# Vision transformer tower with two attention blocks and two mixture-of-experts layers

A Trainium2 kernel in raw Bass, and a series of changes to it. Each change is traced through the code, then its result is given.

The kernel pushes 512 tokens through two attention blocks, each followed by a layer of eight experts, in two halves of 256 tokens. The sync, tensor, scalar, vector and gpsimd queues each run their own program, and named semaphores carry every dependency between them. The interleaved stages are Python generators; `weave` and the `between` argument of `experts` decide, when the kernel is built, how the steps of one stage are interleaved with another stage or with the experts' `up` and `down` calls. The tensor queue writes products into PSUM banks and the scalar and vector queues read them out. The gpsimd queue computes the inverse square roots (`power`), finishes the token mixes and adds the experts' outputs into `acc`, while the sync queue moves the per-head linear systems of the second block through DRAM.

## The inputs

The reference program's inputs, by name, type and shape:

~~~text
x: float32 [32, 3, 64, 64]
L0_tok_W_proj: float32 [192, 768]
L0_tok_b_proj: float32 [192]
L0_tok_g_in: float32 [768]
L0_tok_g_out: float32 [192]
L0_attn_Wq: float32 [192, 192]
L0_attn_bq: float32 [192]
L0_attn_Wk: float32 [192, 192]
L0_attn_bk: float32 [192]
L0_attn_Wv: float32 [192, 192]
L0_attn_bv: float32 [192]
L0_attn_Aq: float32 [2, 192]
L0_attn_Bq: float32 [192, 2]
L0_attn_Ak: float32 [2, 192]
L0_attn_Bk: float32 [192, 2]
L0_attn_Av: float32 [2, 192]
L0_attn_Bv: float32 [192, 2]
L0_attn_Wo: float32 [192, 192]
L0_attn_bo: float32 [192]
L0_attn_Wg: float32 [8, 16]
L0_attn_bg: float32 [8]
L0_attn_gru_const: float32 [1, 12, 1, 1]
L0_attn_rel_embed: float32 [80, 12]
L0_ffn_ln_gamma: float32 [192]
L0_ffn_ln_beta: float32 [192]
L0_ffn_router_w: float32 [192, 8]
L0_ffn_w1: float32 [8, 192, 768]
L0_ffn_w2: float32 [8, 768, 192]
L1_attn_time_maa_x: float32 [1, 1, 192]
L1_attn_time_maa_w: float32 [1, 1, 192]
L1_attn_time_maa_k: float32 [1, 1, 192]
L1_attn_time_maa_v: float32 [1, 1, 192]
L1_attn_time_maa_r: float32 [1, 1, 192]
L1_attn_time_maa_g: float32 [1, 1, 192]
L1_attn_maa_w1: float32 [192, 160]
L1_attn_maa_w2: float32 [5, 32, 192]
L1_attn_time_decay: float32 [1, 1, 192]
L1_attn_decay_w1: float32 [192, 64]
L1_attn_decay_w2: float32 [64, 192]
L1_attn_lucid_temp: float32 [1, 12, 1, 1]
L1_attn_Wr: float32 [192, 192]
L1_attn_Wk: float32 [192, 192]
L1_attn_Wv: float32 [192, 192]
L1_attn_Wg: float32 [192, 192]
L1_attn_Wo: float32 [192, 192]
L1_attn_ln_w: float32 [192]
L1_attn_ln_b: float32 [192]
L1_ffn_gate_w: float32 [192, 8]
L1_ffn_gate_b: float32 [8]
L1_ffn_w1: float32 [8, 192, 768]
L1_ffn_b1: float32 [8, 768]
L1_ffn_w2: float32 [8, 768, 192]
L1_ffn_b2: float32 [8, 192]
~~~

## The kernel

This version passes the check below. Parts that the changes do not touch are left out, as marked.

~~~python
from contextlib import ExitStack
from itertools import chain, islice
import numpy as np
import concourse.bass as bass
from concourse import mybir
F32 = mybir.dt.float32
I32 = mybir.dt.int32
U32 = mybir.dt.uint32
ALU = mybir.AluOpType
ACT = mybir.ActivationFunctionType
AX = mybir.AxisListType
BATCH, T, D, HEADS, HD = 32, 16, 192, 12, 16
TOK = BATCH * T
TILES, HALVES = TOK // 128, 2
HT = TOK // HALVES
BLK = HT // 32
PATCH_DIM, PCH = 768, 6
NEXP, DFF, FCH = 8, 768, 6
D1 = D - 128
SYS = 96
WCOLS = DFF + DFF // 2 + FCH * D
MIX = 5
MIX_ORDER = (1, 2, 0, 3, 4)
RMS_EPS, LN_EPS, GN_EPS = 1e-5, 1e-5, 64e-5
MASKED = -1e30
ARENA = 6610
def _columns(*spec):
    at, out = 0, {}
    for name, width in spec:
        out[name] = (at, width)
        at += width
    return out, at
CONST, NCONST = _columns(
# ... lines 34 to 36 left out
ROW, NROW = _columns(
    ("b_proj", D), ("g_out", D), ("ln_gamma", D), ("ln_beta", D), ("ln_w", D), ("ln_b", D),
    ("gru", HEADS), ("lucid", HEADS), ("gate_b", NEXP), ("bg", 8))
TOKP, NTOKP = _columns(("w", PCH * D), ("gin", PCH))
# ... lines 41 to 45 left out
def vit_tower_kernel(nc, consts, rows, x_t, tok_pack, att0_pack, lora_pack, att1_pack, w_l0, w_l1,
                     p_dram, s_dram, out):
    ctx = ExitStack()
    with ctx:
        def sb(name, shape, dt=F32):
            return ctx.enter_context(nc.sbuf_tensor(name, shape, dt))
        def sem(name):
            return ctx.enter_context(nc.semaphore(name))
        bank = [ctx.enter_context(nc.psum_tensor(f"bank{i}", [128, 512], F32)) for i in range(8)]
# ... lines 55 to 76 left out
        def c(name, p=128):
            a, n = CONST[name]
            return con[0:p, a:a + n]
        def r(name):
            a, n = ROW[name]
            return row[:, a:a + n]
        def col(tile_, table, name, p=128):
            a, n = table[name]
            return tile_[0:p, a:a + n]
# ... lines 86 to 118 left out
        def expanded(n):
            half = scratch[:, n // 2, (n % 2) * 1536:(n % 2 + 1) * 1536]
            a = half[:, 0:1024].rearrange("p (b h k) -> p b h k", b=4, h=8)
            b = half[0:D1, 1024:1536].rearrange("p (b h k) -> p b h k", b=4, h=4)
            return a, b
# ... lines 124 to 152 left out
        PROD_AT = used[1]
# ... lines 154 to 204 left out
        S = {n: sem(n) for n in names}
# ... lines 206 to 211 left out
        def place(copy, dst, quadrants, done):
            src = vals[:].rearrange("p i (g j k) -> p i g j k", g=3, j=4)
            for j in quadrants:
                for b in range(4):
                    copy(dst[32 * j:32 * j + 32, b::4, :, j, :], src[32 * b:32 * b + 32, :, :, j, :]).then_inc(done, 1)
        def after_banks(s):
            return (bx, by, bz) if s else (bank[0], bank[1], bank[2])
        def run(*steps):
            for _ in chain(*steps):
                pass
        def weave(order, **steps):
            for name in order:
                next(steps[name], None)
            for rest in steps.values():
                for _ in rest:
                    pass
        def wait_slots(n):
            for _ in range(n):
                yield
        block = ctx.enter_context(nc.Block())
        def units(m):
            return (3 * (m + 1) + 1) // 2
        def bc(ap, axis, n):
            a = ap.unsqueeze(axis)
            shape = list(a.shape)
            shape[axis] = n
            return a.broadcast_to(shape)
        @block.sync
        def _(sp):
            sp.dma_start(tokp[:], tok_pack).then_inc(S["ld_tok"], 16)
            for ch in range(PCH):
                sp.dma_start(xt[:, ch, :], x_t[:, ch * TOK:(ch + 1) * TOK]).then_inc(ld_x[ch], 16)
            for e in range(NEXP):
                sp.dma_start(wexp[:, e, :], w_l0[e]).then_inc(ld_w[0][e], 16)
            for s in range(HALVES):
                for i in range(2):
                    sp.wait_ge(S["v_ready"], s + 1)
                    sp.wait_ge(S["p_mat"], 2 * s + i + 1)
                    sp.dma_start(p_dram[2 * s + i].rearrange("h p k -> p h k"), pv[:, i]).then_inc(S["st_p"], 16)
                sp.wait_ge(S["st_p"], 32 * (s + 1))
                for i in range(2):
                    src = p_dram[2 * s + i].rearrange("h (b t) k -> (h b) t k", t=T)
                    sp.dma_start(sysm[:, i], src).then_inc(S["ld_g"], 16)
                sp.wait_ge(S["solved"], s + 1)
                for i in range(2):
                    dst = s_dram[2 * s + i].rearrange("h (b t) k -> (h b) t k", t=T)
                    sp.dma_start(dst, sysm[:, i, :, T:]).then_inc(S["st_s"], 16)
                sp.wait_ge(S["st_s"], 32 * (s + 1))
                for i in range(2):
                    sp.dma_start(vals[:, i].rearrange("p (h k) -> p h k", h=HEADS),
                                 s_dram[2 * s + i].rearrange("h p k -> p h k")).then_inc(S["ld_s"], 16)
            for s in range(HALVES):
                sp.wait_ge(S["out_ready"], s + 1)
                for i in range(2):
                    t = 2 * s + i
                    sp.dma_start(out[t], pre[:, t, :]).then_inc(S["st_out"], 16)
            sp.wait_ge(S["st_out"], 16 * TILES)
        @block.tensor
        def _(pe):
# ... lines 271 to 310 left out
            def attention0(s):
# ... lines 312 to 371 left out
                yield
            def route(l, s):
                n = 2 * l + s
                pa, pb, pc = after_banks(1 if l == 0 else s)
                if l == 0:
                    pe.wait_ge(S["x_ready"], s + 1)
                else:
                    pe.wait_ge(S["h3_ready"], s + 1)
                if n == 0:
                    pe.wait_ge(S["ld_att1"], 16)
                transpose_half(xffn if l == 0 else h3, s, pb).then_inc(S["ff_tr"], 1)
                yield
                pe.wait_ge(S["ff_ft"], 3 * (n + 1))
                for i in range(2):
                    o = pc[:, i * NEXP:(i + 1) * NEXP]
                    mm(o, f0[1 + 2 * l][:, s, i * 128:(i + 1) * 128], router[l][:, 0, :], start=True, stop=False)
                    last = mm(o, f1[1 + 2 * l][0:D1, s, i * 128:(i + 1) * 128], router[l][0:D1, 1, :],
                              start=False, stop=True)
                last.then_inc(S["ff_lg"], 1)
                yield
                if l:
                    pe.wait_ge(S["gts_ready"], n + 1)
                    for i in range(2):
                        last = nc.tensor.transpose(pa[0:NEXP, i * 128:(i + 1) * 128], gts[:, 2 * s + i, :], c("ident"))
                    last.then_inc(S["gt_tr"], 1)
                    pe.wait_ge(S["gt_ev"], s + 1)
                    for i in range(2):
                        last = mm(pb[:, i * D:(i + 1) * D], gts_t[:, i, :], b2, start=True, stop=True)
                    last.then_inc(S["b2_mm"], 1)
# ... lines 401 to 418 left out
            def down(l, s, e):
# ... lines 420 to 428 left out
                last.then_inc(S["y_mm"], 1)
            def experts(l, s, between=()):
                pe.wait_ge(S["acc_init"], 2 * l + s + 1)
                between = iter(between)
                for e in range(NEXP):
                    up(l, s, e)
                    next(between, None)
                    if e:
                        down(l, s, e - 1)
                        next(between, None)
                down(l, s, NEXP - 1)
                for _ in between:
                    pass
# ... lines 442 to 529 left out
                for i, bk in enumerate((by, bx)):
                    pe.wait_ge(S["a_mix"], 2 * s + i + 1)
                    a = amix[:, i].rearrange("p h k -> p (h k)")
                    for g in range(3):
                        last = nc.tensor.transpose(bk[:, g * 128:(g + 1) * 128], a[:, g * 128:(g + 1) * 128], c("ident"))
                    last.then_inc(S["a1_at"], 1)
                    yield
            def pair_product(bk, left0, left1, slot):
                xa, xb = expanded(slot)
                for b in range(4):
                    o = bk[32 * b:32 * b + 32, :]
                    mm(o[:, 0:256], left0[:, 32 * b:32 * b + 32], xa[:, b].rearrange("p h k -> p (h k)"),
                       start=True, stop=True)
                    last = mm(o[:, 256:384], left1[:, 32 * b:32 * b + 32], xb[:, b].rearrange("p h k -> p (h k)"),
                              start=True, stop=True)
                return last
            def post1(s):
                pa, pb, pc = after_banks(s)
                pe.wait_ge(S["at_ready"], 2 * (s + 1))
                pe.wait_ge(S["x_placed"], 16 * (s + 1))
                for i in range(2):
                    for b in range(4):
                        n = 4 * i + b
                        for g in range(3):
                            last = mm(pc[32 * b:32 * b + 32, i * D + g * 64:i * D + (g + 1) * 64],
                                      atr[:, i, g, 32 * b:32 * b + 32], vx1[:, n, g].rearrange("p h k -> p (h k)"),
                                      start=True, stop=True)
                last.then_inc(S["a1_y"], 1)
                yield
                pe.wait_ge(S["gn_ready"], s + 1)
                transpose_half(gsq, 0, pa).then_inc(S["a1_ytr"], 1)
                yield
                pe.wait_ge(S["yt_ready"], 2 * (s + 1))
                for i in range(2):
                    o = pc[:, i * D:(i + 1) * D]
                    mm(o, ct0[:, i * 128:(i + 1) * 128], wo1[:, 0, :], start=True, stop=False)
                    last = mm(o, ct1[0:D1, i * 128:(i + 1) * 128], wo1[0:D1, 1, :], start=False, stop=True)
                last.then_inc(S["a1_wo"], 1)
                yield
            tokens()
            composites()
            run(attention0(0), route(0, 0))
            experts(0, 0, chain(attention0(1), wait_slots(1), route(0, 1)))
            experts(0, 1, pre1(0))
            second = pre1(1)
            weave("apapapapapap", a=chain(post1(0), route(1, 0)), p=islice(second, 6))
            experts(1, 0, chain(second, wait_slots(2), post1(1), route(1, 1)))
            experts(1, 1)
        @block.scalar
        def _(act):
            count = [0]
            def link(ins):
                count[0] += 1
                ins.then_inc(S["act_chain"], 1)
                act.wait_ge(S["act_chain"], count[0])
            f = nc.scalar.activation
            def loads():
                act.dma_start(con[:], consts).then_inc(S["ld_const"], 16)
                act.dma_start(row[:], rows.partition_broadcast(128)).then_inc(S["ld_row"], 16)
                act.dma_start(att0[:], att0_pack).then_inc(S["ld_att0"], 16)
                act.dma_start(lora[:], lora_pack).then_inc(S["ld_att0"], 16)
                act.dma_start(att1[:], att1_pack).then_inc(S["ld_att1"], 16)
            def tokens():
                for ch in range(PCH):
                    act.wait_ge(ld_x[ch], 16)
                    f(xsq[:, ch, :], xt[:, ch, :], ACT.Square).then_inc(S["xsq_ready"], 1)
                for t in range(TILES):
                    act.wait_ge(S["y_ready"], t + 1)
                    f(pre[:, t, :], h0[:, t, :], ACT.Square, accum_out=ss[:, 1, t:t + 1]).then_inc(S["y_sq2"], 1)
            def copy_ft(n, s, src, ready, got, inc, full=False):
                act.wait_ge(S[ready], got)
                f(f0[n][:, s, :], src[:, 0:HT], ACT.Copy).then_inc(S[inc], 1)
                f(f1[n][0:D1, s, :], src[0:D1, HT:2 * HT], ACT.Copy).then_inc(S[inc], 1)
                if full:
                    f(f1[n][D1:128, s, :], src[0:D1, HT:2 * HT], ACT.Copy).then_inc(S[inc], 1)
            def attention0(s):
                copy_ft(0, s, bx, "a0_tr", s + 1, "a0_ft")
                yield
                act.wait_ge(S["a0_q"], s + 1)
                f(q0, by[:, 0:HT], ACT.Copy).then_inc(S["q_ready"], 1)
                f(q1, by[0:D1, HT:], ACT.Copy).then_inc(S["q_ready"], 1)
                act.wait_ge(S["gate_in"], s + 1)
                f(vals[:].rearrange("p i k -> p (i k)"), bx[:, 0:2 * D], ACT.Copy).then_inc(S["v_out"], 1)
                g = gates0[:].rearrange("p i h a -> p (i h a)")
                f(g, g, ACT.Exp, scale=-1.0).then_inc(S["gate_exp"], 1)
                yield
                act.wait_ge(S["v_out"], s + 1)
                act.wait_ge(S["vx_zero"], 1)
                place(lambda o, x: f(o, x, ACT.Copy), vx, (0, 1), S["v_placed"])
                yield
                for i, bk in enumerate((bx, by)):
                    act.wait_ge(S["s_shift"], 2 * s + i + 1)
                    p = prob[:, i].rearrange("p h k -> p (h k)")
# ... lines 623 to 632 left out
                yield
            def route(l, s):
                n = 2 * l + s
                pa, pb, pc = after_banks(1 if l == 0 else s)
                copy_ft(1 + 2 * l, s, pb, "ff_tr", n + 1, "ff_ft", full=True)
                yield
                act.wait_ge(S["top_in"], n + 1)
                f(topd[:, :, 1:2], topd[:, :, 0:1], ACT.Exp).then_inc(S["top_exp"], 1)
                yield
                if l:
                    act.wait_ge(S["gt_tr"], s + 1)
                    f(gts_t[:].rearrange("p i k -> p (i k)"), pa[0:NEXP, 0:256], ACT.Copy).then_inc(S["gt_ev"], 1)
# ... lines 645 to 663 left out
            def down(l, s, e):
# ... lines 665 to 672 left out
                if l == 0 and s == 1:
                    act.dma_start(wexp[:, e, :], w_l1[e]).then_inc(ld_w[1][e], 16)
            def experts(l, s, between=()):
                act.wait_ge(S["gts_ready"], 2 * l + s + 1)
                between = iter(between)
                done = 0
                for e in range(NEXP):
                    while done < 3 * (e + 1) // 2:
                        up(l, s, done)
                        done += 1
                    next(between, None)
                    if e:
                        down(l, s, e - 1)
                        next(between, None)
                down(l, s, NEXP - 1)
                for _ in between:
                    pass
            def temperature():
                act.wait_ge(S["temp_in"], 1)
                link(f(temp[:, 1, :], temp[:, 0, :], ACT.Exp, scale=-1.0))
                f(temp[:, 2, :], temp[:, 1, :], ACT.Ln, bias=c("one")).then_inc(S["temp_out"], 1)
            def pre1(s):
                copy_ft(2, s, bx, "a1_tr", s + 1, "a1_ft")
                act.wait_ge(S["a1_dx"], s + 1)
                f(dx0[:], by[:, 0:HT], ACT.Copy).then_inc(S["a1_ft"], 1)
                f(dx1[:], by[0:D1, HT:], ACT.Copy).then_inc(S["a1_ft"], 1)
                yield
                act.wait_ge(S["a1_mt"], s + 1)
                f(mt0, bz[:, 0:HT], ACT.Tanh).then_inc(S["mt_ready"], 1)
                f(mt1, bz[0:32, HT:], ACT.Tanh).then_inc(S["mt_ready"], 1)
                yield
                yield
                yield
                act.wait_ge(S["a1_k"], s + 1)
                link(f(kt0, bz[:, 0:HT], ACT.Copy))
                link(f(kt1, bz[0:D1, HT:], ACT.Copy))
                f(ksq0, kt0, ACT.Square)
                f(ksq1, kt1, ACT.Square).then_inc(S["ksq_ready"], 1)
                yield
                act.wait_ge(S["a1_v"], s + 1)
                f(pv[:, :, :, T:], by[:, 0:2 * D].rearrange("p (i h k) -> p i h k", i=2, h=HEADS), ACT.Copy)\
                    .then_inc(S["v_ready"], 1)
                act.wait_ge(S["a1_n2"], s + 1)
                f(kn0, bx[:, 0:HT], ACT.Sqrt)
                f(kn1, bx[0:D1, HT:], ACT.Sqrt).then_inc(S["n2_ready"], 1)
                yield
                for i in range(2):
                    act.wait_ge(S["gram_in"], 2 * s + i + 1)
                    f(gram[s][i], gram[s][i], ACT.Exp).then_inc(S["gram_exp"], 1)
                yield
                act.wait_ge(S["a1_t1"], s + 1)
                f(t1[0:64, :], by[0:64, 0:HT], ACT.Tanh).then_inc(S["t1_ready"], 1)
                yield
                act.wait_ge(S["a1_w"], s + 1)
                f(ew.rearrange("p i k -> p (i k)"), by[:, 0:2 * D], ACT.Exp).then_inc(S["ew_ready"], 1)
                f(rt0, bz[:, 0:HT], ACT.Copy)
                f(rt1, bz[0:D1, HT:], ACT.Copy).then_inc(S["rk_ready"], 1)
                yield
                act.wait_ge(S["cs_ready"], s + 1)
                for kind, (d, sc) in enumerate(((0, 1.0), (1, -1.0), (0, -1.0), (1, 1.0))):
                    f(ex0[:, kind], cs0[:, :, d, :], ACT.Exp, scale=sc)
                    ins = f(ex1[:, kind], cs1[:, :, d, :], ACT.Exp, scale=sc)
                ins.then_inc(S["ex_ready"], 1)
                yield
                yield
                yield
                for i, bk in enumerate((by, bx)):
                    act.wait_ge(S["a1_at"], 2 * s + i + 1)
                    f(atr[:, i].rearrange("p g k -> p (g k)"), bk[:, 0:384], ACT.Copy).then_inc(S["at_ready"], 1)
                    yield
                act.wait_ge(S["g_raw"], s + 1)
                f(sg[:].rearrange("p i k -> p (i k)"), sg[:].rearrange("p i k -> p (i k)"), ACT.Silu)\
                    .then_inc(S["g_ready"], 1)
            def post1(s):
                pa, pb, pc = after_banks(s)
                act.wait_ge(S["ld_s"], 32 * (s + 1))
                place(lambda o, x: f(o, x, ACT.Copy), vx1, (0, 1), S["x_placed"])
                act.wait_ge(S["y_in"], s + 1)
                f(gsq[:].rearrange("p i k -> p (i k)"), pre[:, 2 * s:2 * s + 2, :].rearrange("p i k -> p (i k)"),
                  ACT.Square).then_inc(S["y_sq"], 1)
                yield
                act.wait_ge(S["a1_ytr"], s + 1)
                f(ct0[:], pa[:, 0:HT], ACT.Copy).then_inc(S["yt_ready"], 1)
                f(ct1[0:D1, :], pa[0:D1, HT:], ACT.Copy).then_inc(S["yt_ready"], 1)
                yield
                yield
            loads()
            tokens()
            temperature()
            run(attention0(0), route(0, 0))
            experts(0, 0, chain(attention0(1), wait_slots(2), route(0, 1)))
            experts(0, 1, pre1(0))
            second = pre1(1)
            weave("apapapapapap", a=chain(post1(0), route(1, 0)), p=islice(second, 6))
            experts(1, 0, chain(second, wait_slots(2), post1(1), route(1, 1)))
            experts(1, 1)
        @block.vector
        def _(dve):
            v = nc.vector
            count = [0]
            def link(ins):
                count[0] += 1
                ins.then_inc(S["dve_chain"], 1)
                dve.wait_ge(S["dve_chain"], count[0])
            def flat(ap):
                return ap.rearrange("p a b -> p (a b)")
            def inv_sqrt(name, n):
                q = order.index(name)
                dve.wait_ge(S["rstd_ready"], q + 1)
                return rstd[:, q % 2, 0:n]
            def ask(name, src, scale, eps):
                q = order.index(name)
                n = width.get(name, 2)
                v.tensor_scalar(var_in[:, q % 2, 0:n], src, scale, eps, ALU.mult, ALU.add).then_inc(S["var_ready"], 1)
            def layer_norm(name, s, src, dst, ready=None):
                for i in range(2):
                    link(v.bn_stats(stats[:, 2 * s + i, :], src[:, 2 * s + i, :]))
                    link(v.bn_aggr(mv[:, 2 * s + i, :], stats[:, 2 * s + i, :]))
                ask(name, mv[:, 2 * s:2 * s + 2, 1], 1.0, LN_EPS)
                rs = inv_sqrt(name, 2)
                for i in range(2):
                    ins = v.tensor_scalar(dst[:, 2 * s + i, :], src[:, 2 * s + i, :], mv[:, 2 * s + i, 0:1],
                                          rs[:, i:i + 1], ALU.subtract, ALU.mult)
                    if i == 1 and ready:
                        ins.then_inc(S[ready], 1)
                        dve.wait_ge(S[ready], s + 1)
                    else:
                        link(ins)
            def tokens():
                dve.wait_ge(S["ld_tok"], 16)
                v.tensor_tensor(wtok, wtok, bc(gin, 2, D), ALU.mult).then_inc(S["wtok_scaled"], 1)
                dve.wait_ge(S["tok_ss"], 1)
                ask("tok1", bank[4][:, 0:4], 1.0 / PATCH_DIM, RMS_EPS)
                rs = inv_sqrt("tok1", 4)
                dve.wait_ge(S["ld_row"], 16)
                dve.wait_ge(S["tok_y"], 1)
                for t in range(TILES):
                    v.scalar_tensor_tensor(h0[:, t, :], bank[t][:, 0:D], rs[:, t:t + 1],
                                           r("b_proj"), ALU.mult, ALU.add).then_inc(S["y_ready"], 1)
                dve.wait_ge(S["y_sq2"], TILES)
                ask("tok2", ss[:, 1, :], 1.0 / D, RMS_EPS)
# ... lines 814 to 851 left out
            def expand(slot, a, d):
                xa, xb = expanded(slot)
                v.tensor_tensor(xa, bc(a, 2, 8), bc(bc(c("head8"), 1, 4), 3, 32), ALU.mult)
                return v.tensor_tensor(xb, bc(d, 2, 4), bc(bc(c("head8", D1)[:, 0:4], 1, 4), 3, 32), ALU.mult)
            def blocks(tile_, i):
                return tile_[:, 128 * i:128 * i + 128].rearrange("p (b k) -> p b k", b=4)
            def attention0(s):
# ... lines 859 to 902 left out
                v.tensor_tensor(xffn[:, a, :], xffn[:, a, :], bc(r("ln_beta"), 1, 2), ALU.add)\
                    .then_inc(S["x_ready"], 1)
            def route(l, s):
                n = 2 * l + s
                pa, pb, pc = after_banks(1 if l == 0 else s)
                dve.wait_ge(S["ff_lg"], n + 1)
                src = pc[:, 0:2 * NEXP].rearrange("p (i k) -> p i k", i=2)
                if l == 0:
                    link(v.tensor_copy(lg[:], src))
                else:
                    link(v.tensor_tensor(lg[:], src, bc(r("gate_b"), 1, 2), ALU.add))
                for i in range(2):
                    link(v.max(top[:, i, :], lg[:, i, :]))
                    link(v.max_index(topi[:, i, :], top[:, i, :], lg[:, i, :]))
                v.tensor_tensor(topd[:, :, 0:1], top[:, :, 1:2], top[:, :, 0:1], ALU.subtract).then_inc(S["top_in"], 1)
                yield
                link(v.tensor_copy(topf[:], topi[:, :, 0:2]))
                dve.wait_ge(S["top_exp"], n + 1)
                link(v.tensor_scalar(topd[:, :, 2:3], topd[:, :, 1:2], 1.0, None, ALU.add))
                link(v.reciprocal(topd[:, :, 2:3], topd[:, :, 2:3]))
                link(v.tensor_tensor(topd[:, :, 1:2], topd[:, :, 1:2], topd[:, :, 2:3], ALU.mult))
                for k in range(2):
                    link(v.tensor_tensor(hot[:, k], bc(c("iota8"), 1, 2), topf[:, :, k:k + 1].broadcast_to([128, 2, NEXP]),
                                         ALU.is_equal))
                    link(v.tensor_tensor(hot[:, k], hot[:, k],
                                         topd[:, :, 2 - k:3 - k].broadcast_to([128, 2, NEXP]), ALU.mult))
                a = slice(2 * s, 2 * s + 2)
                v.tensor_tensor(gts[:, a, :], hot[:, 0], hot[:, 1], ALU.add).then_inc(S["gts_ready"], 1)
                if l == 0:
                    v.tensor_scalar(acc[:, a, :], h1[:, a, :], 2.0, None, ALU.mult).then_inc(S["acc_init"], 1)
                else:
                    yield
                    dve.wait_ge(S["b2_mm"], s + 1)
                    v.tensor_tensor(acc[:, a, :], pb[:, 0:2 * D].rearrange("p (i k) -> p i k", i=2), h3[:, a, :],
                                    ALU.add).then_inc(S["acc_init"], 1)
            def pre1(s):
                fa, fb = f0[2][:, s, :], f1[2][0:D1, s, :]
                dve.wait_ge(S["ld_att1"], 16)
                dve.wait_ge(S["a1_ft"], 4 * (s + 1))
                v.scalar_tensor_tensor(xx0[:], dx0[:], maa[:, 0, 0:1], fa, ALU.mult, ALU.add)
                v.scalar_tensor_tensor(xx1[:], dx1[:], maa[0:D1, 1, 0:1], fb, ALU.mult, ALU.add)\
                    .then_inc(S["a1_xx"], 1)
                yield
                for n, m in enumerate(MIX_ORDER):
                    dve.wait_ge(S["a1_mm"], MIX * s + n + 1)
                    bk = (bx, by, bz)[n % 3]
                    v.scalar_tensor_tensor(xc0[:, m, :], bk[:, 0:HT], maa[:, 0, 1 + m:2 + m], dx0, ALU.add, ALU.mult)
                    v.scalar_tensor_tensor(xc1[:, m, :], bk[0:D1, HT:], maa[0:D1, 1, 1 + m:2 + m], dx1,
                                           ALU.add, ALU.mult).then_inc(S["a1_xd"], 1)
                    if n in (1, 4):
                        yield
                dve.wait_ge(S["n2_ready"], s + 1)
                for kn, kt in ((kn0, kt0), (kn1, kt1)):
                    link(v.tensor_scalar(kn, kn, 1e-12, None, ALU.max))
                    link(v.reciprocal(kn, kn))
                    link(v.tensor_tensor(kn, kn, kt, ALU.mult))
                for i in range(2):
                    expand(i, blocks(kn0, i), blocks(kn1, i)).then_inc(S["kn_ready"], 1)
                yield
                for i, bk in enumerate((bz, bx)):
                    dve.wait_ge(S["a1_gram"], 2 * s + i + 1)
                    link(v.tensor_tensor(gram[s][i], bk[:, 0:384].rearrange("p (h k) -> p h k", h=HEADS),
                                         bc(temp[:, 0, :], 2, 32), ALU.mult))
                    v.tensor_scalar(gram[s][i], gram[s][i], -20.0, 20.0, ALU.max, ALU.min).then_inc(S["gram_in"], 1)
                yield
                for i in range(2):
                    dve.wait_ge(S["gram_exp"], 2 * s + i + 1)
                    link(v.tensor_scalar(pmat[:, i], gram[s][i][:, :, 0:T], c("even"), None, ALU.mult))
                    link(v.scalar_tensor_tensor(pmat[:, i], gram[s][i][:, :, T:], c("odd"), pmat[:, i],
                                                ALU.mult, ALU.add))
                    v.tensor_tensor(pmat[:, i], pmat[:, i], bc(c("eye16"), 1, HEADS), ALU.add)\
                        .then_inc(S["p_mat"], 1)
                yield
                dve.wait_ge(S["a1_g"], s + 1)
                v.tensor_copy(flat(sg), bx[:, 0:2 * D]).then_inc(S["g_raw"], 1)
                yield
                dve.wait_ge(S["a1_cs"], s + 1)
                v.tensor_scalar(cs0.rearrange("p i d k -> p (i d k)"), by[:], -60.0, 60.0, ALU.max, ALU.min)
                v.tensor_scalar(cs1.rearrange("p i d k -> p (i d k)"), bz[0:D1, :], -60.0, 60.0,
                                ALU.max, ALU.min).then_inc(S["cs_ready"], 1)
                yield
                dve.wait_ge(S["ex_ready"], s + 1)
                dve.wait_ge(S["rk_ready"], s + 1)
                for ex, rt, kt in ((ex0, rt0, kt0), (ex1, rt1, kt1)):
                    for kind in range(4):
                        op = rt if kind < 2 else kt
                        link(v.tensor_tensor(ex[:, kind], ex[:, kind], op.rearrange("p (i k) -> p i k", i=2), ALU.mult))
                for i in range(2):
                    for m in range(2):
                        ins = expand((2 + 2 * i + m) % 4, ex0[:, 2 + m, i].rearrange("p (b k) -> p b k", b=4),
                                     ex1[:, 2 + m, i].rearrange("p (b k) -> p b k", b=4))
                    ins.then_inc(S["dk_ready"], 1)
                    yield
                for i, banks in enumerate(((bx, by), (bz, bx))):
                    dve.wait_ge(S["a1_ab"], 2 * s + i + 1)
                    for mask, bk in zip(("lower", "upper"), banks):
                        ins = v.copy_predicated(amix[:, i], bc(c(mask), 1, HEADS).bitcast(I32),
                                                bk[:, 0:384].rearrange("p (h k) -> p h k", h=HEADS))
                        if mask == "lower":
                            link(ins)
                    ins.then_inc(S["a_mix"], 1)
                    yield
            def solve(s):
                dve.wait_ge(S["ld_g"], 32 * (s + 1))
                W = T + HD
                for k in range(T):
                    link(v.reciprocal(piv[:], sysm[:, :, k, k]))
                    link(v.tensor_tensor(sysm[:, :, k, k + 1:W], sysm[:, :, k, k + 1:W], bc(piv[:], 2, W - k - 1),
                                         ALU.mult))
                    if k == T - 1:
                        break
                    pr = prod[:, :, k + 1:T, k + 1:W]
                    link(v.tensor_tensor(pr, bc(sysm[:, :, k + 1:T, k], 3, W - k - 1),
                                         bc(sysm[:, :, k, k + 1:W], 2, T - k - 1), ALU.mult))
                    link(v.tensor_tensor(sysm[:, :, k + 1:T, k + 1:W], sysm[:, :, k + 1:T, k + 1:W], pr, ALU.subtract))
                    yield
                for k in range(T - 1, 0, -1):
                    pr = prod[:, :, 0:k, T:W]
                    link(v.tensor_tensor(pr, bc(sysm[:, :, 0:k, k], 3, HD), bc(sysm[:, :, k, T:W], 2, k), ALU.mult))
                    ins = v.tensor_tensor(sysm[:, :, 0:k, T:W], sysm[:, :, 0:k, T:W], pr, ALU.subtract)
                    if k > 1:
                        link(ins)
                        yield
                ins.then_inc(S["solved"], 1)
            def experts_done(name, n, s, dst, ready):
                dve.wait_ge(S["acc_add"], NEXP * (n + 1))
                layer_norm(name, s, acc, dst, ready)
            def post1(s):
                a = slice(2 * s, 2 * s + 2)
                pa, pb, pc = after_banks(s)
                dve.wait_ge(S["ld_s"], 32 * (s + 1))
                place(v.tensor_copy, vx1, (2, 3), S["x_placed"])
                dve.wait_ge(S["a1_y"], s + 1)
                y = pc[:, 0:2 * D].rearrange("p (n k) -> p n k", k=HD)
                yc = pre[:, a, :].rearrange("p i (h k) -> p (i h) k", k=HD)
                link(v.tensor_reduce(gsum[:], y, AX.X, ALU.add))
                link(v.tensor_scalar(gsum[:], gsum[:], 1.0 / HD, None, ALU.mult))
                v.tensor_tensor(yc, y, bc(gsum[:], 2, HD), ALU.subtract).then_inc(S["y_in"], 1)
                yield
                dve.wait_ge(S["y_sq"], s + 1)
                link(v.tensor_reduce(gsum[:], gsq[:].rearrange("p i (h k) -> p (i h) k", k=HD), AX.X, ALU.add))
                ask(f"gn_{s}", gsum[:], 1.0 / HD, GN_EPS)
                rs = inv_sqrt(f"gn_{s}", 24)
                link(v.tensor_tensor(yc, yc, bc(rs, 2, HD), ALU.mult))
                link(v.tensor_tensor(pre[:, a, :], pre[:, a, :], bc(r("ln_w"), 1, 2), ALU.mult))
                link(v.tensor_tensor(pre[:, a, :], pre[:, a, :], bc(r("ln_b"), 1, 2), ALU.add))
                dve.wait_ge(S["g_ready"], s + 1)
                v.tensor_tensor(gsq[:], pre[:, a, :], sg[:], ALU.mult).then_inc(S["gn_ready"], 1)
                yield
                dve.wait_ge(S["a1_wo"], s + 1)
                v.tensor_tensor(pre[:, a, :], pc[:, 0:2 * D].rearrange("p (i k) -> p i k", i=2), h2[:, a, :],
                                ALU.add).then_inc(S["wo1_read"], 1)
                dve.wait_ge(S["wo1_read"], s + 1)
                layer_norm(f"h3_{s}", s, pre, h3, "h3_ready")
            v.memset(f1[0][D1:D1 + 1, :, :], 1.0).then_inc(S["ones_set"], 1)
            v.memset(ct1[D1:D1 + 1, :], 1.0).then_inc(S["ones_set"], 1)
            tokens()
            composites()
            attention0(0)
            run(route(0, 0))
            attention0(1)
            run(route(0, 1))
            experts_done("h2_0", 0, 0, h2, "h2_ready")
            dve.wait_ge(S["amix_zero"], 1)
            v.memset(t1[64:65, :], 1.0).then_inc(S["t1_ones"], 1)
            weave("pppppp" + "ssss" + "p" + "ss" + "p" + "ss" + "pp" + "sss" + "p" + "sss" + "p", p=pre1(0), s=solve(0))
            experts_done("h2_1", 1, 1, h2, "h2_ready")
            second, solution = pre1(1), solve(1)
            weave("apapapaaa", a=chain(post1(0), route(1, 0)), p=islice(second, 6))
            weave("ssss" + "p" + "ss" + "p" + "ss" + "pp" + "sss" + "p" + "sss" + "p", p=second, s=solution)
            run(post1(1), route(1, 1))
            experts_done("out_0", 2, 0, pre, "out_ready")
            experts_done("out_1", 3, 1, pre, "out_ready")
        @block.gpsimd
        def _(pool):
            g = nc.gpsimd
            def power(name):
                q, n = order.index(name), width.get(name, 2)
                pool.wait_ge(S["var_ready"], q + 1)
                g.tensor_tensor(rstd[:, q % 2, 0:n], var_in[:, q % 2, 0:n], c("neghalf").broadcast_to([128, n]),
                                ALU.pow).then_inc(S["rstd_ready"], 1)
            def add_experts(l, s, first=0, end=NEXP):
                a = slice(2 * s, 2 * s + 2)
                for e in range(first, end):
                    m = (2 * l + s) * NEXP + e
                    pool.wait_ge(S["y_act"], m + 1)
                    if e == 0:
                        pool.wait_ge(S["acc_init"], 2 * l + s + 1)
                    else:
                        pool.wait_ge(S["acc_add"], m)
                    g.tensor_tensor(acc[:, a, :], acc[:, a, :], ysc[:, m % 2], ALU.add).then_inc(S["acc_add"], 1)
            def mixes(s, first=0, end=MIX):
                for n, m in list(enumerate(MIX_ORDER))[first:end]:
                    pool.wait_ge(S["a1_xd"], MIX * s + n + 1)
                    g.tensor_tensor(xc0[:, m, :], xc0[:, m, :], f0[2][:, s, :], ALU.add)
                    g.tensor_tensor(xc1[:, m, :], xc1[:, m, :], f1[2][0:D1, s, :], ALU.add).then_inc(S["xc_ready"], 1)
            g.memset(amix[:], 0.0).then_inc(S["amix_zero"], 1)
            g.memset(vx1[:], 0.0).then_inc(S["vx_zero"], 1)
            pool.wait_ge(S["ld_const"], 16)
            power("tok1")
            power("tok2")
            power("a0_0")
            power("f0_0")
            add_experts(0, 0, end=3)
            power("a0_1")
            power("f0_1")
            add_experts(0, 0, first=3)
            power("h2_0")
            add_experts(0, 1, end=1)
            mixes(0)
            add_experts(0, 1, first=1)
            power("h2_1")
            power("gn_0")
            mixes(1, end=2)
            power("h3_0")
            mixes(1, first=2)
            add_experts(1, 0, end=4)
            power("gn_1")
            power("h3_1")
            add_experts(1, 0, first=4)
            power("out_0")
            add_experts(1, 1)
            power("out_1")
def _constants():
    p = np.arange(128)
    img = p // T
    same = img[:, None] == img[None, :]
    a, b = p[:, None], p[None, :]
    shift = np.where(same, 0.5 * (np.abs(a - b) == 1) - 1.0 * (a == b), 0.0)
    mid = (b // T) * T + T // 2
    cf = np.where(same, 1.0 * (a <= b) - 1.0 * (a <= mid), 0.0)
    cb = np.where(same, 1.0 * (a < b) - 1.0 * (a < mid), 0.0)
    k = np.arange(32)
    own = (p[:, None] % 32) // T == k[None, :] // T
    key, tok = k[None, :] % T, p[:, None] % T
    head24 = np.concatenate([p[:, None] // HD == np.arange(HEADS)[None, :],
                             8 + p[:, None] // HD == np.arange(HEADS)[None, :]], 1)
    anti = a == T - 1 - b % T
    parts = {
        "ident": np.eye(128), "shift": shift, "cums": -np.concatenate([cf, cb], 1), "headsum": same,
        "head8": p[:, None] // HD == np.arange(8)[None, :], "quad4": p[:, None] // 32 == np.arange(4)[None, :],
        "head12": head24, "off_pair": np.where(own, 0.0, MASKED), "even": (img % 2 == 0)[:, None],
        "odd": (img % 2 == 1)[:, None], "lower": own & (key <= tok), "upper": own & (key > tok),
        "anti16": anti, "iota8": np.tile(np.arange(8), (128, 1)), "one": np.ones((128, 1)),
        "neghalf": np.full((128, 1), -0.5), "eye16": tok == np.arange(T)[None, :]}
    return np.ascontiguousarray(np.concatenate([np.asarray(parts[n], np.float32) for n in CONST], 1))
def _chunks(a, extra=None):
    out = np.zeros((128, 2) + a.shape[1:], np.float32)
    out[:, 0] = a[:128]
    out[:D1, 1] = a[128:]
    if extra is not None:
        out[D1, 1] = extra
    return out
def _pack(table, parts):
    cols = []
    for name in table:
        a = np.asarray(parts[name], np.float32)
        a = a.reshape(a.shape[0], -1)
        cols.append(np.concatenate([a, np.zeros((128 - a.shape[0], a.shape[1]), np.float32)], 0))
    return np.ascontiguousarray(np.concatenate(cols, 1))
def _expert_weights(w1, w2):
    tail = w1[:, 128:].reshape(NEXP, D1, FCH // 2, 2, 128).transpose(0, 3, 1, 2, 4).reshape(NEXP, 128, -1)
    low = w2.reshape(NEXP, FCH, 128, D).transpose(0, 2, 1, 3).reshape(NEXP, 128, -1)
    return np.ascontiguousarray(np.concatenate([w1[:, :128], tail, low], 2))
def kernel(**inputs):
    import concourse.bacc as _bacc
# ... lines 1169 to 1184 left out
    att0 = _pack(ATT0, {
# ... lines 1186 to 1188 left out
        "wg": _chunks(np.tile(a0["Wg"].T, (HEADS, 1))),
# ... lines 1190 to 1208 left out
    args = [nc.dram_tensor(n, a.shape, F32, kind="ExternalInput").ap() for n, a in arrays.items()]
    scratch = [nc.dram_tensor("p_scratch", (TILES, HEADS, 128, T + HD), F32, kind="Internal").ap(),
               nc.dram_tensor("s_scratch", (TILES, HEADS, 128, HD), F32, kind="Internal").ap()]
    out = nc.dram_tensor("out", (TILES, 128, D), F32, kind="ExternalOutput").ap()
# ... lines 1213 to 1216 left out
~~~

## The check

Each version is built for the chip and then run in the instruction-level simulator with its race detector on. The run must end, and the outputs must be finite and agree with the reference within bounds. A version can fail by a data race (a PSUM bank conflict among them), a semaphore race, a deadlock, NaN or inf, wrong values, a read of memory that it has not written, or a refusal by the build. The simulator fills memory that was never written with NaN and refuses most reads of bytes that still belong to an earlier tile.

## Change 1, to the kernel above

~~~diff
--- before.py
+++ after.py
@@ -1116,10 +1116,10 @@
             mixes(1, end=2)
             power("h3_0")
             mixes(1, first=2)
-            add_experts(1, 0, end=4)
+            add_experts(1, 0, end=6)
             power("gn_1")
             power("h3_1")
-            add_experts(1, 0, first=4)
+            add_experts(1, 0, first=6)
             power("out_0")
             add_experts(1, 1)
             power("out_1")
~~~

The change makes the gpsimd queue add six experts of `add_experts(1, 0)`, where it added four, before `power("gn_1")` and `power("h3_1")`. Two things are to be checked: whether the scalar queue issues `down` for expert 5 before it waits on `a1_ytr`, and whether the tensor queue issues the sixth `y_mm` before it waits on `gn_ready`.

The scalar `weave` uses six of the fourteen yields of `pre1(1)`, so eight fill slots 1 to 8 of `experts(1, 0)`. Slot 9 is the closing `Silu` and the first wait slot, slot 10 the second, slot 11 the first step of `post1(1)`, and slot 12 holds `act.wait_ge(S["a1_ytr"], s + 1)` for 2. Expert 4's `down` falls between slots 10 and 11, expert 5's after slot 12. That wait therefore stands in front of the sixth `down`.

On the tensor queue `pe.wait_ge(S["gn_ready"], s + 1)` precedes the transposes that raise `a1_ytr`. An early sixth `y_mm` changes nothing while the scalar `down` for it is not reached.

The sixth add has m = 21 and needs `y_act` 22; 16 + 5 = 21 are signalled. The scalar queue waits for `a1_ytr` 2, the tensor queue for `gn_ready` 2, and the vector queue, before raising it, for `rstd_ready` 11. Ten `power` calls come first; `power("gn_1")` is the eleventh and now stands behind the sixth add. The circle is closed.

Verdict: it deadlocks.

Result: the version deadlocked.

~~~text
DeadlockException: Deadlock detected!
simulate(): machine quiescent with 18 timeline(s) still parked — deadlock:
  Core 0: DVE waits for PL, PL waits for ACT, ACT waits for PE, PE waits for DVE.
  Core 0: DVE is stuck at I-3271 (TensorTensor, kernel.py:1046): rstd_ready (Sem212) is 10 and must be >= 11. PL I-3480 (TensorTensor, kernel.py:1082) would add 1, but comes 2 instructions after I-3477, where PL is stuck; 3 mor
~~~

## Change 2, to the kernel above

~~~diff
--- before.py
+++ after.py
@@ -972,15 +972,12 @@
                                                 ALU.mult, ALU.add))
                     v.tensor_tensor(pmat[:, i], pmat[:, i], bc(c("eye16"), 1, HEADS), ALU.add)\
                         .then_inc(S["p_mat"], 1)
-                yield
                 dve.wait_ge(S["a1_g"], s + 1)
                 v.tensor_copy(flat(sg), bx[:, 0:2 * D]).then_inc(S["g_raw"], 1)
-                yield
                 dve.wait_ge(S["a1_cs"], s + 1)
                 v.tensor_scalar(cs0.rearrange("p i d k -> p (i d k)"), by[:], -60.0, 60.0, ALU.max, ALU.min)
                 v.tensor_scalar(cs1.rearrange("p i d k -> p (i d k)"), bz[0:D1, :], -60.0, 60.0,
                                 ALU.max, ALU.min).then_inc(S["cs_ready"], 1)
-                yield
                 dve.wait_ge(S["ex_ready"], s + 1)
                 dve.wait_ge(S["rk_ready"], s + 1)
                 for ex, rt, kt in ((ex0, rt0, kt0), (ex1, rt1, kt1)):
@@ -992,7 +989,6 @@
                         ins = expand((2 + 2 * i + m) % 4, ex0[:, 2 + m, i].rearrange("p (b k) -> p b k", b=4),
                                      ex1[:, 2 + m, i].rearrange("p (b k) -> p b k", b=4))
                     ins.then_inc(S["dk_ready"], 1)
-                    yield
                 for i, banks in enumerate(((bx, by), (bz, bx))):
                     dve.wait_ge(S["a1_ab"], 2 * s + i + 1)
                     for mask, bk in zip(("lower", "upper"), banks):
@@ -1001,7 +997,6 @@
                         if mask == "lower":
                             link(ins)
                     ins.then_inc(S["a_mix"], 1)
-                    yield
             def solve(s):
                 dve.wait_ge(S["ld_g"], 32 * (s + 1))
                 W = T + HD
~~~

The change removes the yields after `p_mat` in the vector queue's `pre1`, so its later stages run as one step instead of alternating with `solve`. Two things are to be checked: whether the waits from `a1_g` through `a1_ab` can be met without any later `solve` or `post1` step, and whether rewrites of `sg` and the `expanded` slots stay ordered after their earlier readers.

In the printed order 4 + 2 + 2 + 3 + 3 = 14 `solve` steps stand between `p_mat` and the last `a_mix` of a half. `solve` has 30 steps, and `ins.then_inc(S["solved"], 1)` is in the thirtieth; the earlier ones raise `dve_chain`, on which `link` itself waits. The kernel above thus meets `a1_g` through `a1_ab` without that half's `solved`. For half 1, `"apapapaaa"` still finishes `post1(0)` and `acc_init` first, and `post1(1)` follows both weaves either way. The merged step loses no signal that its waits need.

`sg` of half 0 is read by the multiply that raises `gn_ready`. The tensor queue waits for that before raising `a1_wo`, and the vector queue waits for `a1_wo` 1 before it rewrites `sg`. Slots 0 and 1 hold `kn`; both `a1_gram` waits precede `p_mat`. The merged step then fills `(2 + 2 * i + m) % 4`: slots 2, 3, then 0, 1. Half 0's readers of all four are covered by `a1_ab` 1 and 2, waited for at the end of `pre1(0)`. None of these orderings rests on a yield.

Verdict: it passes the check.

Result: the version passed the check.

## Change 3, to the kernel above

~~~diff
--- before.py
+++ after.py
@@ -764,7 +764,7 @@
             experts(0, 1, pre1(0))
             second = pre1(1)
             weave("apapapapapap", a=chain(post1(0), route(1, 0)), p=islice(second, 6))
-            experts(1, 0, chain(second, wait_slots(2), post1(1), route(1, 1)))
+            experts(1, 0, chain(second, post1(1), route(1, 1)))
             experts(1, 1)
         @block.vector
         def _(dve):
~~~

The change removes `wait_slots(2)` from the scalar queue's `experts(1, 0)`, so its `post1(1)` starts two slots earlier while the tensor queue keeps its slots. Two things are to be checked: whether the tensor queue can reach `a1_y` and `a1_ytr` without scalar work queued behind the `y_in` and `a1_ytr` waits, and whether the four adds before `power("gn_1")` have their `y_act` by then.

Eight yields of the scalar `pre1(1)` fill slots 1 to 8. Slot 9 runs the `Silu` and goes straight into `post1(1)`: `place`, then `act.wait_ge(S["y_in"], s + 1)` for 2. It belongs to e = 4, where `while done < 3 * (e + 1) // 2:` has issued 7 `up` calls; the eighth comes at e = 5.

The tensor queue's `a1_y` step needs `x_placed` 32. In the kernel above the scalar queue's last eight stand in slot 11, behind its `down` of expert 4, which takes the tensor product of expert 4. So the unchanged tensor queue issues that product before `a1_y`. The product needs `units(4)` = 8 `up` results, and 7 exist.

The four adds need `y_act` 20, and `down` of experts 0 to 3 precedes slot 9, so they are served.

The circle avoids gpsimd. Scalar waits for `y_in` 2; vector, before raising it, for `a1_y` 2 with the count at 1; tensor, before `a1_y`, for the eighth `up`; and that `up` is queued behind `y_in`.

Verdict: it deadlocks.

Result: the version deadlocked.

~~~text
DeadlockException: Deadlock detected!
simulate(): machine quiescent with 16 timeline(s) still parked — deadlock:
  Core 0: DVE waits for PE, PE waits for ACT, ACT waits for DVE.
  Core 0: DVE is stuck at I-3261 (TensorReduce, kernel.py:1038): a1_y (Sem202) is 1 and must 
~~~
